# A change to a kernel

A Trainium2 kernel in raw Bass. Each change is traced through the code before it is run; then its result is given, and at the end why.

## The inputs

From the reference program:

~~~python
kernel_name = 'mk_cond_seq_d2_seqx_r4_d69f15'
~~~

The reference program's inputs, by name, type and shape:

~~~text
x: float32 [16, 256, 256]
cond_1024: float32 [16, 256]
condB_cfgscale: float32 [16]
L0_cond_norm_in_w: float32 [256]
L0_cond_pre_w: float32 [256, 256]
L0_cond_harm_w: float32 [256, 16]
L0_cond_harm_b: float32 [256]
L0_cond_style_w: float32 [256, 256]
L0_cond_merge_w: float32 [256, 512]
L0_cond_merge_b: float32 [256]
L0_cond_ffn_w1: float32 [1024, 256]
L0_cond_ffn_b1: float32 [1024]
L0_cond_ffn_w2: float32 [256, 1024]
L0_cond_ffn_b2: float32 [256]
L0_cond_norm_out_w: float32 [256]
L1_cond_W_ada: float32 [256, 256]
L1_cond_b_ada: float32 [256]
L1_cond_ln1_g: float32 [256]
L1_cond_ln1_b: float32 [256]
L1_cond_Wqkv: float32 [3072, 256]
L1_cond_qn_g: float32 [64]
L1_cond_qn_b: float32 [64]
L1_cond_kn_g: float32 [64]
L1_cond_kn_b: float32 [64]
L1_cond_Wout: float32 [256, 1024]
L1_cond_mlp_g: float32 [256]
L1_cond_mlp_b: float32 [256]
L1_cond_Wgate: float32 [8, 256]
L1_cond_fc1s: float32 [8, 1024, 256]
L1_cond_b1s: float32 [8, 1024]
L1_cond_fc2s: float32 [8, 256, 1024]
L1_cond_b2s: float32 [8, 256]
~~~

## The kernel

This version passes the check below. Parts that the changes do not touch are left out, as marked.

~~~python
from contextlib import ExitStack
import numpy as np
import concourse.bass as bass
from concourse import mybir
F32 = mybir.dt.float32
F32R = mybir.dt.float32r
I32 = mybir.dt.int32
U32 = mybir.dt.uint32
ALU = mybir.AluOpType
ACT = mybir.ActivationFunctionType
AX = mybir.AxisListType.X
P = 128
NB, T, D = 16, 256, 256
TT, KT = T // P, D // P
# ... lines 15 to 18 left out
H, HD = 16, 64
HW = H * HD
# ... lines 21 to 26 left out
def live(b):
    return not isinstance(b, int) or 0 <= b < NB
def wait(eng, sem, per, b, n):
    if n <= 0:
        b, n = b - 1, n + per
    if live(b):
        eng.wait_ge(sem, b * per + n)
class Links:
    def __init__(self, eng, sem):
        self.eng, self.sem, self.base, self.n = eng, sem, 0, 0
    def __call__(self, ins):
        ins.then_inc(self.sem, 1)
        self.n += 1
        self.eng.wait_ge(self.sem, self.base + self.n)
    def settle(self):
        self.eng.wait_ge(self.sem, self.base + self.n)
# ... lines 43 to 46 left out
        self.before = self.base + self.n
# ... lines 48 to 52 left out
def rsqrt_op(nc, k, v, y, t):
# ... lines 54 to 56 left out
    if k == 1:
        return vec.tensor_scalar(y.bitcast(I32), t.bitcast(I32), -1.0, float(MAGIC), ALU.mult, ALU.add)
# ... lines 59 to 62 left out
    return vec.scalar_tensor_tensor(y, t, 1.5, y, ALU.add, ALU.mult)
def moments_op(nc, k, stats, mean, var, d):
    vec = nc.vector
    if k == 0:
        return vec.tensor_tensor(d, stats[:, :, 1], stats[:, :, 4], ALU.subtract)
    if k == 1:
        return vec.tensor_tensor(mean, stats[:, :, 1], stats[:, :, 4], ALU.add)
    if k == 2:
        return vec.tensor_tensor(var, stats[:, :, 2], stats[:, :, 5], ALU.add)
# ... lines 72 to 75 left out
    if k == 5:
        return vec.tensor_scalar(var, var, 1.0 / D, LN_EPS, ALU.mult, ALU.add)
    return vec.scalar_tensor_tensor(var, d, 0.25, var, ALU.mult, ALU.add)
# ... lines 79 to 96 left out
def build(nc, a, out):
    top = ExitStack()
    with top:
# ... lines 100 to 103 left out
        banks = [top.enter_context(nc.psum_tensor(f"bank{i}", [P, 512], F32)) for i in range(8)]
# ... lines 105 to 113 left out
        landing, center, wgate = sbuf(top, "landing", [P, 4, H // 2 * T]), sbuf(top, "center", [P, P]), sbuf(top, "wgate", [P, KT, E])
# ... lines 115 to 126 left out
        def load_attention(sp):
            for t, src in ((qk_raw, a["wqk"].rearrange("(m p) n -> p m n", p=P)), (center[:, :], a["center"]),
                           (v_raw, a["wv"].rearrange("(k p) n -> p k n", p=P)), (o_raw, a["wout"].rearrange("(k p) n -> p k n", p=P)),
                           (wgate[:, :, :], a["wgate"].rearrange("(k p) n -> p k n", p=P))):
                sp.dma_start(t, src).then_inc(att_loaded, 16)
# ... lines 132 to 140 left out
def first_block(nc, a, exponent, banks, ident, x1_rows, hbias, cols, target_rows, load_attention, weights, rows_of, sbuf, sems):
# ... lines 142 to 145 left out
    with s:
# ... lines 147 to 152 left out
        with ExitStack() as u:
# ... lines 154 to 169 left out
            def low_part(eng, i):
                hi, lo, at, n, _, _ = pieces[i]
                return eng.tensor_tensor(lo[:, :, :].rearrange("p k n -> p (k n)"), raw[:, at:at + n],
                                         hi[:, :, :].rearrange("p k n -> p (k n)").bitcast(F32), ALU.subtract)
            with nc.Block() as block:
                @block.sync
                def _(sp):
                    for t, src in ((ident[:, :], a["ident"]), (harm[:, :], a["harm"]), (harm_w[:, :], a["harm_w"]),
# ... lines 178 to 182 left out
                        sp.dma_start(t, src).then_inc(consts_in, 16)
# ... lines 184 to 188 left out
                def _(act):
                    for (_, _, at, n, src, k), arrived in zip(pieces, weights_in):
                        act.dma_start(raw[:, at:at + n].rearrange("p (k n) -> p k n", k=k),
                                      src.rearrange("(k p) n -> p k n", p=P)).then_inc(arrived, 16)
# ... lines 193 to 199 left out
                    for (hi, _, at, n, _, _), arrived in zip(pieces, weights_in):
                        act.wait_ge(arrived, 16)
                        nc.scalar.activation(hi[:, :, :].rearrange("p k n -> p (k n)"), raw[:, at:at + n], ACT.Copy).then_inc(hi_done, 1)
# ... lines 203 to 228 left out
                def _(dve):
# ... lines 230 to 240 left out
                    for m in range(KT):
                        link(nc.vector.tensor_scalar(hbias[:, m, :], banks[2][:, m * NB:(m + 1) * NB],
                                                     cols[:, LN1_B + m:LN1_B + m + 1], cols[:, B_ADA + m:B_ADA + m + 1],
                                                     ALU.add, ALU.add))
                    dve.wait_ge(harm_done, 1)
                    for t in range(TT):
                        last = nc.vector.tensor_tensor(gate[:, t, :], banks[1][:, t * D:(t + 1) * D], harm_b[:, :], ALU.add)
# ... lines 248 to 286 left out
        def at(t, step):
            return isinstance(t, int) and t == step
        def steps(eng, step, link=None, per=0):
            for t in range(FIRST, LOOP):
                step(t)
            with eng.Fori(0, LOOPS) as i:
# ... lines 293 to 299 left out
        with nc.Block() as block:
# ... lines 301 to 333 left out
            def _(pe):
                def transposes(bank, src):
                    for k in range(KT):
                        for t in range(TT):
                            last = nc.tensor.transpose(bank[:, k * T + t * P:k * T + (t + 1) * P], src[:, t, k * P:(k + 1) * P], ident[:, :])
# ... lines 339 to 388 left out
                def step(t):
                    old, now, nxt, far, new = t - 1, t, t + 1, t + 2, t + 3
# ... lines 391 to 401 left out
                    if live(old):
                        ffn2(old, 0)
                        ffn2(old, 1)
# ... lines 405 to 434 left out
            def _(act):
                def gelu(b, g):
# ... lines 437 to 444 left out
                    nc.scalar.activation(hid_h[:, 2 * g:2 * g + 2, :], hid[:, 2 * g:2 * g + 2, :], ACT.Copy).then_inc(hid_hi, 1)
                def squares(src, dead, to):
                    for i in range(TT):
                        last = nc.scalar.activation(dead[:, i, :], src[:, i, :], ACT.Square, accum_out=to[:, i:i + 1])
                    return last
                def weight_high(f):
                    act.wait_ge(centered, f + 1)
                    nc.scalar.activation(wq_h[:, f // 4, f % 4 * 512:(f % 4 + 1) * 512], wq_banks[f][:, :], ACT.Copy).then_inc(wq_hi, 1)
                def step(t):
# ... lines 454 to 461 left out
                    if live(new):
                        wait(act, xn_T, 1, new, 1)
                        wait(act, folded, 1, new - 1, 1)
                        for k in range(KT):
                            last = nc.scalar.activation(xnT[:, k, 0:T], xn_bank[:, k * T:(k + 1) * T], ACT.Copy,
# ... lines 467 to 472 left out
                    if live(far):
                        wait(act, xT_in, 16, far, 16)
                        wait(act, mrg_done, 1, nxt, 1)
                        nc.scalar.activation(xT_h[:, :, :], xT[:, :, :], ACT.Copy).then_inc(xT_hi, 1)
# ... lines 477 to 482 left out
                    if live(far):
                        wait(act, bl_T, 1, far, 1)
                        wait(act, mrg_done, 1, nxt, 1)
                        nc.scalar.activation(bl_h[:, :, :].rearrange("p k t -> p (k t)"), bl_bank[:, :], ACT.Copy).then_inc(bl_hi, 1)
                    if live(now):
                        gelu(now, 1)
                    if live(nxt):
                        wait(act, h_T, 1, nxt, 1)
                        wait(act, h_split, 1, now, 1)
                        for k in range(KT):
                            last = nc.scalar.activation(hT[:, k, :], hn_bank[:, k * T:(k + 1) * T], ACT.Copy,
# ... lines 494 to 507 left out
                    if at(t, NB - 3):
                        act.wait_ge(att_loaded, 80)
                        for k in range(KT):
                            nc.scalar.activation(wq_h[:, k, 2 * HW:], v_raw[:, k, :], ACT.Copy).then_inc(wv_hi, 1)
# ... lines 512 to 519 left out
            def _(pool):
                def hidden_low(b, g):
                    wait(pool, hid_hi, G1, b, g + 1)
                    nc.gpsimd.tensor_tensor(hid_l[:, 2 * g:2 * g + 2, :], hid[:, 2 * g:2 * g + 2, :],
                                            hid_h[:, 2 * g:2 * g + 2, :].bitcast(F32), ALU.subtract).then_inc(hid_lo, 1)
                nc.gpsimd.memset(exponent[:, :], -0.5).then_inc(exponent_set, 1)
                pool.wait_ge(exponent_set, 1)
                def step(t):
                    old, now, nxt, far, new, next_ = t - 1, t, t + 1, t + 2, t + 3, t + 4
                    if live(old):
                        hidden_low(old, G1 - 1)
# ... lines 531 to 541 left out
                    if live(old):
                        wait(pool, x_again_in, 16, old, 16)
                        wait(pool, x1_done, 1, old - 1, 1)
                        nc.gpsimd.tensor_tensor(x_b2[:, :, :], x_again[:, :, :], ffn_b2[:, :].unsqueeze(1).to_broadcast([P, TT, D]), ALU.add).then_inc(x_kept, 1)
                    if live(new):
                        wait(pool, padded, 1, new, 1)
                        nc.gpsimd.tensor_tensor(pair[:, :, :], xnT[:, :, 0:T + 2], xnT[:, :, 1:T + 3], ALU.add).then_inc(paired, 1)
                        wait(pool, paired, 1, new, 1)
                        wait(pool, fold_split, 1, new - 1, 1)
                        nc.gpsimd.tensor_tensor(fold[:, :, :], pair[:, :, 0:T], pair[:, :, 2:T + 2], ALU.add).then_inc(folded, 1)
# ... lines 552 to 555 left out
                    if live(far):
                        wait(pool, xT_hi, 1, far, 1)
                        nc.gpsimd.tensor_tensor(xT_l[:, :, :], xT[:, :, :], xT_h[:, :, :].bitcast(F32), ALU.subtract).then_inc(xT_lo, 1)
                    if at(t, NB):
                        pool.wait_ge(a_hi, 1)
                        nc.gpsimd.tensor_tensor(fold_l[:, :, :], fold[:, :, :], fold_h[:, :, :].bitcast(F32), ALU.subtract).then_inc(a_lo, 1)
# ... lines 562 to 566 left out
            def _(dve):
                link = Links(dve, links)
                def split(hi, lo, src):
                    link(nc.vector.tensor_copy(hi, src))
                    return nc.vector.tensor_tensor(lo, src, hi.bitcast(F32), ALU.subtract)
                def weight_low(f):
                    dve.wait_ge(wq_hi, f + 1)
                    hi = wq_h[:, f // 4, f % 4 * 512:(f % 4 + 1) * 512]
                    nc.vector.tensor_tensor(wq_l[:, f // 4, f % 4 * 512:(f % 4 + 1) * 512], wq_banks[f][:, :], hi.bitcast(F32), ALU.subtract).then_inc(wq_lo, 1)
                def step(t):
                    old, now, nxt, far, new, next_ = t - 1, t, t + 1, t + 2, t + 3, t + 4
                    if live(far):
# ... lines 579 to 584 left out
                        for i in range(TT):
                            last = nc.vector.tensor_tensor_reduce(out=junk[:, :], in0=gf[:, i, :], in1=trow_b[:, 0:D], scale=1.0,
                                                                  scalar=0.0, op0=ALU.mult, op1=ALU.add, accum_out=dots[:, i:i + 1])
# ... lines 588 to 592 left out
                    if at(t, NB - 1):
                        dve.wait_ge(spread_out, 1)
                        for n in range(TT):
                            nc.vector.tensor_scalar(x_t[:, n, :], x_t[:, n, :], moment[:, n, 0:1], rstd[:, n:n + 1], ALU.subtract, ALU.mult).then_inc(normed_x, 1)
# ... lines 597 to 602 left out
                    if live(nxt):
                        wait(dve, mrg_done, 1, nxt, 1)
                        wait(dve, hn_done, 1, nxt - 1, 1)
                        nc.vector.tensor_tensor(y[:, :, :], mrg_bank[:, :].rearrange("p (t d) -> p t d", t=TT),
                                                merge_b[:, :].unsqueeze(1).to_broadcast([P, TT, D]), ALU.add).then_inc(y_done, 1)
# ... lines 608 to 610 left out
                    if live(far):
# ... lines 612 to 614 left out
                        link(nc.vector.tensor_scalar(dots[:, :], dots[:, :], trow_b[:, D:D + 1], 1.0, ALU.mult, ALU.add))
                        link(nc.vector.tensor_scalar(mix[:, :], dots[:, :], trow_b[:, D + 1:D + 2], None, ALU.mult))
                        link(nc.vector.tensor_scalar(keep[:, :], mix[:, :], -1.0, 1.0, ALU.mult, ALU.add))
# ... lines 618 to 620 left out
                    if live(nxt):
                        wait(dve, y_squared, 1, nxt, 1)
                        nc.vector.tensor_scalar(y_sums[:, :], y_sums[:, :], 1.0 / D, RMS_EPS, ALU.mult, ALU.add).then_inc(y_ready, 1)
                    if live(far):
                        for i in range(TT):
                            last = nc.vector.scalar_tensor_tensor(blend[:, i, :], trow_b[:, 0:D], mix[:, i:i + 1], gfs[:, i, :], ALU.mult, ALU.add)
# ... lines 627 to 633 left out
                    if live(next_):
                        wait(dve, x_squared, 1, next_, 1)
                        nc.vector.tensor_scalar(x_sums[:, :], x_sums[:, :], 1.0 / D, RMS_EPS, ALU.mult, ALU.add).then_inc(x_ready, 1)
                    if live(far):
                        wait(dve, bl_hi, 1, far, 1)
                        wait(dve, mrg_done, 1, nxt, 1)
                        nc.vector.tensor_tensor(bl_l[:, :, :].rearrange("p k t -> p (k t)"), bl_bank[:, :],
                                                bl_h[:, :, :].rearrange("p k t -> p (k t)").bitcast(F32), ALU.subtract).then_inc(bl_lo, 1)
                    if live(old):
                        wait(dve, ffn2_done, TT, old, TT)
                        wait(dve, x_kept, 1, old, 1)
                        wait(dve, x1_out, 16, old - 1, 16)
                        nc.vector.tensor_tensor(x1[:, :, :], out_bank[:, :].rearrange("p (t d) -> p t d", t=TT), x_b2[:, :, :],
                                                ALU.add).then_inc(x1_done, 1)
# ... lines 648 to 657 left out
                    if at(t, NB - 2):
# ... lines 659 to 665 left out
                        nc.vector.tensor_scalar(var_eps[:, :], moment[:, :, 1], LN_EPS, None, ALU.add).then_inc(spread_in, 1)
                        for k in range(KT):
                            dve.wait_ge(wv_hi, k + 1)
                            nc.vector.tensor_tensor(wq_l[:, k, 2 * HW:], v_raw[:, k, :], wq_h[:, k, 2 * HW:].bitcast(F32), ALU.subtract)
                        weight_low(0)
                        weight_low(1)
                        nc.vector.tensor_scalar(cols[:, QN_G:QN_B + 1], cols[:, QN_G:QN_B + 1], -HD ** -0.5, None, ALU.mult).then_inc(q_scaled, 1)
# ... lines 673 to 681 left out
TR_FILLS = [("x2", 0, 1), ("gates", 0, 3), ("proj", 0, 4), ("qk", 0, 5), ("qk", 1, 6), ("qk", 2, 7), ("h", 0, 8), ("qk", 3, 9),
            ("proj", 1, 10), ("qk", 4, 11), ("qk", 5, 12), ("qk", 6, 13), ("qk", 7, 14)]
TR_LAG = {"h": 2, "proj": -1, "x2": -2, "gates": -2, "qk": 1}
TR_PER = {"h": 1, "proj": TT, "x2": 1, "gates": 1, "qk": 8}
PAIRS = H // 2
# ... lines 687 to 693 left out
OUT_STATS_PAIR, OUT_ROOT_PAIR, OUT_APPLY_PAIR = 7, 1, 2
X2_PAIR = 6
QKC = 4
def pair_at(t, s, lag, odd):
    return (t, s - lag, odd) if s >= lag else (t - 1, s - lag + PAIRS, 1 - odd)
def values_at(t, s, odd):
    if isinstance(t, int) and t == NB - 1:
        return [(t - 1, PAIRS - 1, 1 - odd)] if s == 0 else [(t, s - 2, odd)] if s > 1 else []
    return [pair_at(t, s, 1, odd)]
def taken_at(t, s, odd):
    if isinstance(t, int) and t == NB - 1:
        return [pair_at(t, s, 2, odd)] if s < 2 else [(t, s - 3, odd)] if s > 2 else []
    if isinstance(t, int) and t == NB:
        return [(t - 1, q, 1 - odd) for q in {0: (PAIRS - 3, PAIRS - 2), 2: (PAIRS - 1,)}.get(s, ())]
    return [pair_at(t, s, 2, odd)]
def chunks_at(t, s):
    if s < 0:
        t, s = t - 1, s + PAIRS
    return [(t + 2 if j < AHEAD else t + 1, j) for j in range(len(CHUNKS)) if CHUNK_PAIRS[j] == s]
def fill_at(t, i):
    if i < 0:
        t, i = t - 1, i + 2 * PAIRS
# ... lines 716 to 719 left out
def attention(nc, exponent, weights, rows_of, banks, ident, x1_rows, hbias, cols, x2_rows, logit, out, a, halves, sbuf, sems):
# ... lines 721 to 724 left out
    with s:
# ... lines 726 to 732 left out
        ssq = sbuf(s, "ssq", [P, TT, 2 * H])
        rq, rt = sbuf(s, "rq", [P, TT, 2 * H]), sbuf(s, "rt", [P, 2 * H])
# ... lines 735 to 740 left out
        o_h, o_l = ([sbuf(s, f"o_{p}{i}", [P, HW // P, T], F32R) for i in range(2)] for p in "hl")
        x2 = sbuf(s, "x2", [P, TT, D])
        proj = sbuf(s, "proj", [P, TT, D])
        x2T = proj
        ew_raw = sbuf(s, "ew_raw", [P, 512])
        ew_h, ew_l = (sbuf(s, f"ew_{p}", [P, 512], F32R) for p in "hl")
        tr, chunk_bank, score_bank, pT_bank, o_bank = banks[0], banks[1:3], banks[3:5], banks[5:7], banks[7]
        (x1_again_in, tr_proj, tr_x2, tr_gates, tr_qk, out_proj, out_x2, out_gates, out_qk,
         chunk_done, chunk_out, summed, rooted, normed, scored, lowest, exped, inverted, shared, pT_done, pT_act, pT_dve,
         pv_done, o_hi, o_lo, x2_done, x2_stored, ew_in, ew_hi, ew_lo, ew_stored, out_spread, out_root, out_normed, x2n_stored, wo_hi, wo_lo, links) = sems(
            s, "x1_again_in tr_proj tr_x2 tr_gates tr_qk out_proj out_x2 out_gates out_qk "
               "chunk_done chunk_out summed rooted normed scored lowest exped inverted shared pT_done pT_act pT_dve "
# ... lines 753 to 758 stand in the diff
            while True:
                at -= 1
                if at < 0:
                    at, t = at + len(TR_FILLS), t - 1
                    if isinstance(t, int) and t < -3:
                        return
                n, j, _ = TR_FILLS[at]
                b = t + TR_LAG[n]
                if live(b):
                    eng.wait_ge(drained[n], b * TR_PER[n] + j + 1)
                    return
        def steps(eng, step, link=None, per=0):
            for t in (-2, -1, 0, 1):
                step(t, t % 2)
            with eng.Fori(0, NB // 2 - 3) as i:
# ... lines 774 to 781 left out
        with nc.Block() as block:
            @block.sync
            def _(sp):
                def load_piece(b, c):
                    if c < 2:
                        src = a["fc1s"][bass.ds(b * P, P), c * 512:(c + 1) * 512]
                        dst = ew_raw[:, :]
                    else:
                        src = a["fc2s"][bass.ds(b * (4 * P) + (c - 2) * 2 * P, 2 * P), :].rearrange("(k p) n -> p k n", p=P)
                        dst = ew_raw[:, :].rearrange("p (k n) -> p k n", n=D)
                    sp.dma_start(dst, src).then_inc(ew_in, 16)
                def pieces(b, cs):
                    for c in cs:
                        if live(b):
                            wait(sp, ew_lo, 4, b, c + 1)
                            for n, part in enumerate((ew_h, ew_l)):
                                sp.dma_start(halves[c // 2 * 2 + n][bass.ds(b, 1), :, c % 2 * 512:(c % 2 + 1) * 512].rearrange("s p n -> p (s n)"),
                                             part[:, :].bitcast(F32)).then_inc(ew_stored, 16)
# ... lines 800 to 803 left out
                def step(t, odd):
# ... lines 805 to 810 left out
                    if live(b):
                        wait(sp, tr_x2, 1, b - 1, 1)
                        wait(sp, x2_stored, 16, b - 1, 16)
                        wait(sp, out_normed, TT, b - 1, TT)
                        sp.dma_start(x2[:, :, :], x1_rows[bass.ds(b * T, T), :].rearrange("(t p) d -> p t d", p=P)).then_inc(x1_again_in, 16)
                    pieces(t, (1,))
                    b = t + 3
                    if live(b):
                        wait(sp, tr_h, 1, b - 1, 1)
                        sp.dma_start(x1[:, :, :], x1_rows[bass.ds(b * T, T), :].rearrange("(t p) d -> p t d", p=P)).then_inc(x1_in, 16)
# ... lines 821 to 827 stand in the diff
                sp.wait_ge(x2_stored, 16 * NB)
                sp.wait_ge(x2n_stored, 16 * NB)
                sp.wait_ge(ew_stored, 128 * NB)
            @block.tensor
            def _(pe):
                def scores(t, s, odd):
                    if s == 0:
                        wait(pe, out_qk, 8, t, 8)
                    wait(pe, exped, H, t, 2 * s)
                    for n in range(TT):
                        for side in range(2):
                            r = slice(side * HD, (side + 1) * HD)
                            mm = nc.tensor.matmul(score_bank[side][:, n * T:(n + 1) * T], qT[odd][r, s, n * P:(n + 1) * P],
# ... lines 841 to 843 left out
                def transposes(b, q):
                    if isinstance(b, int) and b == NB - 1:
                        wait(pe, pT_act, PAIRS, b, q)
                        wait(pe, pT_dve, PAIRS, b, q)
                    for side in range(2):
                        wait(pe, shared, H, b, 2 * q + side + 1)
                        for m in range(TT):
                            for n in range(TT):
                                last = nc.tensor.transpose(pT_bank[side][:, m * T + n * P:m * T + (n + 1) * P],
                                                           prob[q % 2 * 2 + side][:, n, m * P:(m + 1) * P], ident[:, :])
                        last.then_inc(pT_done, 1)
# ... lines 855 to 867 stand in the diff
                    wait(pe, o_lo, PAIRS, b, PAIRS)
                    if first(b):
                        pe.wait_ge(wo_lo, 1)
                    tr_free(pe, t, "proj", n)
                    product(nc, tr[:, 0:D], lambda k: (o_h[its][:, k, n * P:(n + 1) * P], o_l[its][:, k, n * P:(n + 1) * P]),
                            lambda k: (wo_h[:, k, :], wo_l[:, k, :]), range(HW // P)).then_inc(tr_proj, 1)
                def project_last(ks, its):
                    for n in range(TT):
                        for k in ks:
                            if n == 0:
# ... lines 878 to 884 stand in the diff
                def chunk(b, j):
                    n, c = CHUNKS[j]
                    if j == 0:
                        wait(pe, a_hi, 1, b, 1)
                        wait(pe, a_lo, 1, b, 1)
                    wait(pe, chunk_out, 12, b, j - 1)
                    product(nc, chunk_bank[j % 2][:, :],
                            lambda k: (a_h[:, k, n * P:(n + 1) * P], a_l[:, k, n * P:(n + 1) * P]),
                            lambda k: (wq_h[:, k, c * 512:(c + 1) * 512], wq_l[:, k, c * 512:(c + 1) * 512]),
                            range(KT)).then_inc(chunk_done, 1)
                def fill(t, i):
                    b, name, j = fill_at(t, i)
                    if name in (None, "proj") or not live(b) or name == "h" and first(b):
                        return
                    if name == "h":
                        wait(pe, normed_x, TT, b, TT)
# ... lines 901 to 907 stand in the diff
                    if name == "h":
                        for k in range(KT):
                            for n in range(TT):
                                last = nc.tensor.transpose(tr[:, k * T + n * P:k * T + (n + 1) * P], x1[:, n, k * P:(k + 1) * P], ident[:, :])
                        last.then_inc(tr_h, 1)
                    if name == "qk":
                        for m in range(4):
                            last = nc.tensor.transpose(tr[:, m * P:(m + 1) * P], raw[:, j, m * P:(m + 1) * P], ident[:, :])
                        last.then_inc(tr_qk, 1)
                    if name == "x2":
                        for k in range(KT):
                            for n in range(TT):
                                last = nc.tensor.transpose(tr[:, k * T + n * P:k * T + (n + 1) * P], x2[:, n, k * P:(k + 1) * P], ident[:, :])
                        last.then_inc(tr_x2, 1)
                    if name == "gates":
                        for n in range(TT):
                            for k in range(KT):
                                last = nc.tensor.matmul(tr[:, n * E:(n + 1) * E], x2T[:, k, n * P:(n + 1) * P], wgate[:, k, :],
                                                        start=(k == 0), stop=(k == KT - 1))
                        last.then_inc(tr_gates, 1)
                def finish(t, its):
# ... lines 929 to 934 stand in the diff
                    project_last((PAIRS - 2,), its)
                    project_last((PAIRS - 1,), its)
                def step(t, odd):
                    if isinstance(t, int) and t == NB:
                        finish(t, 1 - odd)
                        return
                    for s in range(PAIRS):
                        b, q, _ = pair_at(t, s, 1, odd)
# ... lines 943 to 951 left out
                        if name == "proj" and live(c):
                            project(t, c, n, 1 - odd)
                        for b, q, its in values_at(t, s, odd):
                            if live(b):
                                values(b, q, its)
# ... lines 957 to 959 left out
            def _(act):
                def exps(t, s):
                    for side in range(2):
                        at = s % 2 * 2 + side
                        wait(act, lowest, H, t, 2 * s + side + 1)
                        wait(act, pT_done, H, t, 2 * s + side - 3)
                        for n in range(TT):
                            last = nc.scalar.activation(prob[at][:, n, :], score_bank[side][:, n * T:(n + 1) * T], ACT.Exp,
                                                        bias=shift[:, at, n:n + 1], scale=-1.0, accum_out=denom[:, at, n:n + 1])
                        last.then_inc(exped, 1)
                def empty(b, name, j, its):
                    if name is None or not live(b) or name == "h" and first(b):
                        return
                    if name == "h":
                        wait(act, tr_h, 1, b, 1)
                        wait(act, a_lo, 1, b - 1, 1)
                        for k in range(KT):
                            last = nc.scalar.activation(aT[:, k, :], tr[:, k * T:(k + 1) * T], ACT.Identity,
                                                        bias=hbias[:, k, bass.ds(b, 1)], scale=cols[:, LN1_G + k:LN1_G + k + 1])
                        last.then_inc(out_h, 1)
                    if name == "qk":
                        wait(act, tr_qk, 8, b, j + 1)
                        if isinstance(b, int) and b == 1:
                            act.wait_ge(wo_lo, 1)
                        dst, g = (qT, QN_G) if j % 4 < 2 else (kT, KN_G)
# ... lines 985 to 995 stand in the diff
                    if name == "gates":
                        wait(act, tr_gates, 1, b, 1)
                        nc.scalar.activation(logit[:, bass.ds(b * TT, TT), :], tr[:, 0:TT * E].rearrange("p (n e) -> p n e", n=TT), ACT.Copy).then_inc(out_gates, 1)
                def chunk(b, j, odd):
                    n, c = CHUNKS[j]
                    wait(act, chunk_done, 12, b, j + 1)
                    if c < QKC:
                        e = n * QKC + c
                        wait(act, tr_qk, 8, b - 1, e + 1)
                        nc.scalar.activation(raw[:, e, :], chunk_bank[j % 2][:, :], ACT.Copy)
                        wait(act, summed, 8, b, e - 1)
                        nc.scalar.activation(raw_sq[e % 2][:, :], chunk_bank[j % 2][:, :], ACT.Square).then_inc(chunk_out, 1)
                    else:
                        wait(act, pv_done, PAIRS, b - 2, PAIRS)
                        nc.scalar.activation(v[1 - odd][:, n, (c - QKC) * 512:(c - QKC + 1) * 512], chunk_bank[j % 2][:, :], ACT.Copy).then_inc(chunk_out, 1)
                nc.scalar.activation(flat(wo_h[:, :, :]), flat(o_raw), ACT.Copy).then_inc(wo_hi, 1)
                def step(t, odd):
                    for s in range(PAIRS):
                        for b, q, its in taken_at(t, s, odd):
                            if live(b):
# ... lines 1016 to 1022 stand in the diff
                        b, q, _ = pair_at(t, s, 1, odd)
                        if live(b):
                            wait(act, pT_done, H, b, 2 * q + 1)
                            wait(act, pv_done, PAIRS, b, q - 1)
                            nc.scalar.activation(pT[q % 2 * 2][:, :, :].rearrange("p m n -> p (m n)"), pT_bank[0][:, :], ACT.Copy).then_inc(pT_act, 1)
                        if fill_at(t, 2 * s)[1] != "proj":
                            empty(*fill_at(t, 2 * s), 1 - odd)
                        for c, j in chunks_at(t, s):
                            if live(c):
                                chunk(c, j, odd)
                        if fill_at(t, 2 * s)[1] == "proj":
                            empty(*fill_at(t, 2 * s), 1 - odd)
                        if live(t) and s % 2 == 0:
                            wait(act, ew_in, 64, t, 16 * (s // 2 + 1))
                            wait(act, ew_stored, 128, t, 32 * (s // 2))
                            nc.scalar.activation(ew_h[:, :], ew_raw[:, :], ACT.Copy).then_inc(ew_hi, 1)
                steps(act, step)
            @block.gpsimd
            def _(pool):
                def norm(b, i):
                    for n in range(TT):
                        c = i - NORM_SLOT[n]
                        if live(b) and 0 <= c < QKC:
                            if c == 0:
                                wait(pool, rooted, TT, b, n + 1)
                            part = raw[:, n * QKC + c, :].rearrange("p (h d) -> p h d", h=8)
                            nc.gpsimd.tensor_tensor(part, part, rq[:, n, c * 8:(c + 1) * 8].unsqueeze(2).to_broadcast([P, 8, HD]), ALU.mult).then_inc(normed, 1)
                def divide(t, s, side):
                    at = s % 2 * 2 + side
                    wait(pool, inverted, H, t, 2 * s + side + 1)
                    nc.gpsimd.tensor_tensor(prob[at][:, :, :], prob[at][:, :, :], share[:, at, :].unsqueeze(2).to_broadcast([P, TT, T]),
                                            ALU.mult).then_inc(shared, 1)
                pool.wait_ge(wo_hi, 1)
                nc.gpsimd.tensor_tensor(flat(wo_l[:, :, :]), flat(o_raw), flat(wo_h[:, :, :]).bitcast(F32), ALU.subtract).then_inc(wo_lo, 1)
                def step(t, odd):
                    far, new, old = t + 2, t + 1, t - 1
                    for s in range(PAIRS):
                        norm(new, 2 * s)
                        if live(t - 2) and s == OUT_ROOT_PAIR:
                            wait(pool, out_spread, 1, t - 2, 1)
                            nc.gpsimd.tensor_tensor(out_rstd[:, :], out_var[:, :], exponent[:, :].to_broadcast([P, TT]), ALU.pow).then_inc(out_root, 1)
# ... lines 1064 to 1070 stand in the diff
                        if live(t):
                            divide(t, s, 0)
                        if live(far) and not first(far) and s == SPLIT_PAIR:
                            wait(pool, a_hi, 1, far, 1)
                            wait(pool, chunk_done, 12, far - 1, 12)
                            nc.gpsimd.tensor_tensor(a_l[:, :, :], aT[:, :, :], a_h[:, :, :].bitcast(F32), ALU.subtract).then_inc(a_lo, 1)
                        if live(t):
                            divide(t, s, 1)
                        norm(new, 2 * s + 1)
                steps(pool, step)
            @block.vector
            def _(dve):
                link = Links(dve, links)
                def chains(t, i, spot):
                    new, next_ = t + 1, t + 3
                    for n in range(TT):
                        k = (i - SUM_SLOT[n]) * SPOTS + spot
                        if live(new) and 0 <= k <= RSQRT_OPS:
                            if k == 0:
                                wait(dve, summed, 8, new, (n + 1) * QKC)
                                link.note(nc.vector.tensor_scalar(ssq[:, n, :], ssq[:, n, :], 1.0 / HD, LN_EPS, ALU.mult, ALU.add))
# ... lines 1092 to 1103 left out
                        link.note(nc.vector.bn_aggr(moment[:, k, :], stats[:, k, :]))
                    if live(next_) and k == TT:
                        link.settle()
                        nc.vector.tensor_scalar(var_eps[:, :], moment[:, :, 1], LN_EPS, None, ALU.add).then_inc(spread_in, 1)
                    k = spot if i == APPLY_SLOT else -1
                    if live(next_) and 0 <= k < TT:
                        wait(dve, spread_out, 1, next_, 1)
                        nc.vector.tensor_scalar(x1[:, k, :], x1[:, k, :], moment[:, k, 0:1], rstd[:, k:k + 1], ALU.subtract, ALU.mult).then_inc(normed_x, 1)
# ... lines 1112 to 1118 stand in the diff
                        elif part <= 2 * TT:
                            n = part - TT - 1
                            link.note(nc.vector.bn_aggr(out_moment[:, n, :], out_stats[:, n, :]))
# ... lines 1122 to 1128 stand in the diff
                                                ALU.subtract, ALU.mult).then_inc(out_normed, 1)
                def total(b, j):
                    n, c = CHUNKS[j]
                    if live(b) and c < QKC:
                        wait(dve, chunk_out, 12, b, j + 1)
                        nc.vector.tensor_reduce(ssq[:, n, c * 8:(c + 1) * 8], raw_sq[c % 2][:, :].rearrange("p (h d) -> p h d", h=8), AX, ALU.add).then_inc(summed, 1)
                def lowest_of(t, s, side):
                    wait(dve, scored, H, t, 2 * s + side + 1)
                    nc.vector.tensor_reduce(shift[:, s % 2 * 2 + side, :], score_bank[side][:, :].rearrange("p (n m) -> p n m", n=TT), AX, ALU.min).then_inc(lowest, 1)
                def invert(t, s, side):
                    at = s % 2 * 2 + side
                    wait(dve, exped, H, t, 2 * s + side + 1)
                    wait(dve, shared, H, t, 2 * s + side - 3)
                    nc.vector.reciprocal(share[:, at, :], denom[:, at, :]).then_inc(inverted, 1)
                def step(t, odd):
                    far = t + 2
                    for s in range(PAIRS):
                        i = 2 * s
                        before = chunks_at(t, s - 1)
                        if live(t):
                            lowest_of(t, s, 0)
                            lowest_of(t, s, 1)
# ... lines 1151 to 1157 stand in the diff
                        if live(b):
                            wait(dve, pT_done, H, b, 2 * q + 2)
                            wait(dve, pv_done, PAIRS, b, q - 1)
                            nc.vector.tensor_copy(pT[q % 2 * 2 + 1][:, :, :].rearrange("p m n -> p (m n)"), pT_bank[1][:, :]).then_inc(pT_dve, 1)
                        chains(t, i, 0)
                        chains(t, i, 1)
                        for part in range(TT + 1):
                            out_norm(t, s, part)
# ... lines 1166 to 1172 left out
                        if s == OUT_STATS_PAIR:
                            for part in range(TT + 1, 2 * TT + 2):
                                out_norm(t, s, part)
# ... lines 1176 to 1186 left out
                        if live(t) and s % 2 == 1:
                            wait(dve, ew_hi, 4, t, s // 2 + 1)
                            wait(dve, ew_stored, 128, t, 32 * (s // 2))
                            nc.vector.tensor_tensor(ew_l[:, :], ew_raw[:, :], ew_h[:, :].bitcast(F32), ALU.subtract).then_inc(ew_lo, 1)
                steps(dve, step, link, LINKS_ATTENTION)
LINKS_ATTENTION = 60
def experts(nc, a, halves, banks, ident, cols, x2_rows, logit, out, sbuf, sems):
    s = ExitStack()
    with s:
# ... lines 1196 to 1207 left out
        def load_weights(sp, arrived, tiles, parts, e, odd):
            for w, src in zip(tiles, parts):
                sp.dma_start(w[odd][:, :, :].rearrange("p k n -> p (k n)").bitcast(F32).rearrange("p (s c) -> p s c", s=2),
                             src[bass.ds(e * 2, 2), :, :].rearrange("s p c -> p s c")).then_inc(arrived[odd], 16)
# ... lines 1212 to 1215 left out
        with ExitStack() as u:
# ... lines 1217 to 1232 left out
            (loaded, centred, exped, gated, tr_gates, counted, totalled, masked, tr_masks, masks_out, tiles_before, spread_before, ranked,
# ... lines 1234 to 1236 left out
            with nc.Block() as block:
                @block.sync
                def _(sp):
                    for t, src in ((tables[:, :], a["tables"]), (steps32[:, :], a["counts"][:, 0:32]), (steps16[:, :], a["counts"][:, 36 + TILES:52 + TILES]),
                                   (quarter[:, :], a["counts"][:, 32:36]), (token[:, :], a["counts"][:, 36:36 + TILES])):
                        sp.dma_start(t, src).then_inc(loaded, 16)
# ... lines 1243 to 1248 left out
                def _(act):
                    act.wait_ge(centred, 1)
                    nc.scalar.activation(gates[:, :, :], gates[:, :, :], ACT.Exp).then_inc(exped, 1)
# ... lines 1252 to 1279 left out
                def _(dve):
# ... lines 1281 to 1284 left out
                    vec.tensor_tensor(gates[:, :, :], logit[:, :, :], wide(peak), ALU.subtract).then_inc(centred, 1)
                    dve.wait_ge(exped, 1)
                    link(vec.tensor_reduce(denom[:, :], gates[:, :, :], AX, ALU.add))
# ... lines 1288 to 1291 left out
                    vec.tensor_tensor(gate_l[:, :, :], gates[:, :, :], gate_h[:, :, :].bitcast(F32), ALU.subtract)
# ... lines 1293 to 1305 left out
                    with dve.Fori(0, DIGITS // TURN) as i:
                        link.enter(i, 4 * TURN)
                        for n in range(TURN):
                            if n:
                                link.settle()
                            for k in range(1, 4):
                                last = vec.tensor_scalar(junk[:, k - 1, :], by_expert[:, :], trial[:, k:k + 1].bitcast(F32), None, ALU.is_ge, ALU.add,
# ... lines 1313 to 1323 left out
                    for n, (m, test) in enumerate(((above, ALU.is_gt), (tied, ALU.is_equal))):
                        for i in range(2):
                            last = vec.tensor_scalar(m[:, i * P:(i + 1) * P], by_expert[:, i * P:(i + 1) * P], prefix[:, 0:1], None, test, ALU.add,
# ... lines 1327 to 1337 left out
                    vec.scalar_tensor_tensor(flat(tied_at), banks[5][:, 0:2 * P], float(-TOKENS), flat(tied_in), ALU.add, ALU.mult)
                    dve.wait_ge(ranked, 2)
                    link(vec.scalar_tensor_tensor(flat(above_at), banks[4][:, 0:2 * P], float(-TOKENS), flat(above_b), ALU.add, ALU.mult))
                    link(vec.tensor_tensor(flat(slot_i), flat(above_at), flat(tied_at), ALU.add))
# ... lines 1342 to 1366 left out
        def there(e):
            return not isinstance(e, int) or 0 <= e < E
        def first(e):
            return isinstance(e, int) and e == 0
        def wait_e(eng, sem, per, e, n):
            if n <= 0:
                e, n = e - 1, n + per
            if there(e):
                eng.wait_ge(sem, e * per + n)
        def steps(eng, step, link=None, per=0):
            for t in range(-3, 1):
                step(t, t % 2)
            with eng.Fori(0, (E - 3) // 2) as i:
# ... lines 1380 to 1387 left out
        with nc.Block() as block:
            @block.sync
            def _(sp):
                def step(t, odd):
                    e = t + 2
                    if there(t) and there(e):
                        if not isinstance(e, int):
# ... lines 1395 to 1449 left out
            def _(act):
                def step(t, odd):
                    new = t + 1
                    if there(t):
                        act.wait_ge(b1_in, 16)
                        for m in range(G2):
# ... lines 1456 to 1461 left out
                            nc.scalar.activation(hid_h[:, m, :], hid[:, m, :], ACT.Copy).then_inc(hid_hi, 1)
# ... lines 1463 to 1471 left out
            def _(pool):
                holds = Links(pool, held)
                def hold():
                    pool.wait_ge(held, holds.base + holds.n)
                    nc.gpsimd.tensor_tensor(idle[:, 1:2], idle[:, 0:1], idle[:, 0:1], ALU.add).then_inc(held, 1)
# ... lines 1477 to 1479 left out
                def step(t, odd):
# ... lines 1481 to 1488 left out
                    if there(t):
                        wait_e(pool, scattered, 16 * CC, t - 1, 16 * CC)
                        for c in range(CC):
                            wait_e(pool, y_done, CC, t, c + 1)
                            hold()
                            nc.gpsimd.indirect_dma_start(out=out, out_offset=bass.IndirectOffsetOnAxis(ap=index[odd][:, c:c + 1], axis=0),
                                                         in_=yw[:, c, :], in_offset=None, compute_op=ALU.add).then_inc(scattered, 16)
# ... lines 1496 to 1498 left out
            def _(dve):
                link = Links(dve, links)
                vec = nc.vector
                def weigh(t, c, odd):
# ... lines 1503 to 1506 left out
                    link(vec.tensor_tensor(y[:, c:c + 1, :], fc2_bank[c // 2][:, c % 2 * D:(c % 2 + 1) * D].unsqueeze(1), b2[:, bass.ds(t, 1), :], ALU.add))
                    vec.tensor_scalar(yw[:, c, :], y[:, c, :], share[odd][:, c:c + 1], None, ALU.mult).then_inc(y_done, 1)
                def step(t, odd):
                    new, later, latest = t + 1, t + 2, t + 3
                    for m in range(G2):
                        if there(t):
                            wait_e(dve, hid_hi, G2, t, m + 1)
                            wait_e(dve, fc2_done, CC, t - 1, CC)
                            vec.tensor_tensor(hid_l[:, m, :], hid[:, m, :], hid_h[:, m, :].bitcast(F32), ALU.subtract).then_inc(hid_lo, 1)
# ... lines 1516 to 1525 left out
                    if there(later):
# ... lines 1527 to 1530 left out
                        link(vec.tensor_reduce(fields[:, :, :].rearrange("p f c -> p (f c)"), picked[:, :, :], AX, ALU.add))
                        link(vec.tensor_tensor(next_share[:, :], fields[:, 1, :], fields[:, 2, :], ALU.add))
                        vec.tensor_copy(next_index[:, :], fields[:, 0, :]).then_inc(indexed, 1)
                    if there(new):
# ... lines 1535 to 1537 left out
                        vec.tensor_tensor(g_l[:, :, :], gT[:, :, :], g_h[:, :, :].bitcast(F32), ALU.subtract).then_inc(g_split, 1)
# ... lines 1539 to 1565 left out
def laid_out(v):
# ... lines 1567 to 1579 left out
    return {
# ... lines 1581 to 1592 left out
        "center": np.kron(np.eye(2), np.eye(HD) - np.ones((HD, HD)) / HD).astype(np.float32),
# ... lines 1594 to 1610 left out
~~~

## The check

Each version is built for the chip and then run in the instruction-level simulator with its race detector on. The run must end, and the outputs must be finite and agree with the reference within bounds. A version can fail by a data race, a semaphore race, a deadlock, NaN or inf, wrong values, a read of memory that it has not written, or a refusal by the build. The simulator fills memory that was never written with NaN and refuses most reads of bytes that still belong to an earlier tile.

## Change 1, to the kernel above

~~~diff
--- before.py
+++ after.py
@@ -753,6 +753,16 @@
                "pv_done o_hi o_lo x2_done x2_stored ew_in ew_hi ew_lo ew_stored out_spread out_root out_normed x2n_stored wo_hi wo_lo att_links")
         def first(b):
             return isinstance(b, int) and b == 0
+        last_proj = chunk_bank[0], score_bank[0]
+        def closing(b):
+            return isinstance(b, int) and b == NB - 1
+        def values_bank(b, q):
+            return chunk_bank[1] if closing(b) and q % 2 else o_bank
+        def wait_x2(eng, b):
+            if closing(b):
+                wait(eng, out_proj, TT, b, TT)
+            else:
+                wait(eng, x2_done, 1, b, 1)
         drained = {"h": out_h, "proj": out_proj, "x2": out_x2, "gates": out_gates, "qk": out_qk}
         def tr_free(eng, t, name, j):
             at = [f[:2] for f in TR_FILLS].index((name, j))
@@ -821,7 +831,7 @@
                     pieces(t, (2,))
                     b = t - 1
                     if live(b):
-                        wait(sp, x2_done, 1, b, 1)
+                        wait_x2(sp, b)
                         sp.dma_start(out[bass.ds(b * T, T), :].rearrange("(t p) d -> p t d", p=P), x2[:, :, :]).then_inc(x2_stored, 16)
                     pieces(t, (3,))
                 steps(sp, step)
@@ -855,13 +865,13 @@
                 def values(b, q, its):
                     wait(pe, pT_act, PAIRS, b, q + 1)
                     wait(pe, pT_dve, PAIRS, b, q + 1)
-                    wait(pe, o_lo, PAIRS, b, q)
+                    wait(pe, o_lo, PAIRS, b, max(q - 1, 0) if closing(b) else q)
                     if q == 0:
                         wait(pe, chunk_out, 12, b, 12)
                     for m in range(TT):
                         for side in range(2):
                             h = 2 * q + side
-                            last = nc.tensor.matmul(o_bank[side * HD:(side + 1) * HD, 0:T], v[its][:, m, h * HD:(h + 1) * HD],
+                            last = nc.tensor.matmul(values_bank(b, q)[side * HD:(side + 1) * HD, 0:T], v[its][:, m, h * HD:(h + 1) * HD],
                                                     pT[q % 2 * 2 + side][:, m, :], start=(m == 0), stop=(m == TT - 1))
                     last.then_inc(pv_done, 1)
                 def project(t, b, n, its):
@@ -878,7 +888,7 @@
                                 wait(pe, o_lo, PAIRS, NB - 1, k + 1)
                             oh, ol = (o[its][:, k, n * P:(n + 1) * P] for o in (o_h, o_l))
                             for i, (l, r) in enumerate(((oh, wo_h), (oh, wo_l), (ol, wo_h))):
-                                last = nc.tensor.matmul(chunk_bank[n][:, 0:D], l, r[:, k, :], start=(k == 0 and i == 0),
+                                last = nc.tensor.matmul(last_proj[n][:, 0:D], l, r[:, k, :], start=(k == 0 and i == 0),
                                                         stop=(k == PAIRS - 1 and i == 2))
                         if k == PAIRS - 1:
                             last.then_inc(tr_proj, 1)
@@ -901,7 +911,7 @@
                     if name == "qk":
                         wait(pe, normed, 8, b, j + 1)
                     if name == "x2":
-                        wait(pe, x2_done, 1, b, 1)
+                        wait_x2(pe, b)
                     if name == "gates":
                         wait(pe, out_x2, 1, b, 1)
                     tr_free(pe, t, name, j)
@@ -929,6 +939,7 @@
                     fill(t, 1)
                     values(t - 1, PAIRS - 2, its)
                     transposes(t - 1, PAIRS - 1)
+                    wait(pe, exped, H, t - 1, H)
                     project_last(range(PAIRS - 2), its)
                     fill(t, 3)
                     values(t - 1, PAIRS - 1, its)
@@ -985,11 +996,10 @@
                         nc.scalar.activation(dst[its][:, j % 2 * 4:j % 2 * 4 + 4, j // 4 * P:(j // 4 + 1) * P],
                                              tr[:, :].rearrange("p (m n) -> p m n", m=4), ACT.Identity,
                                              bias=cols[:, g + 1:g + 2], scale=cols[:, g:g + 1]).then_inc(out_qk, 1)
-                    if name == "proj":
+                    if name == "proj" and not closing(b):
                         wait(act, tr_proj, TT, b, j + 1)
                         wait(act, tr_gates, 1, b - 1, 1)
-                        src = chunk_bank[j] if isinstance(b, int) and b == NB - 1 else tr
-                        nc.scalar.activation(proj[:, j, :], src[:, 0:D], ACT.Copy).then_inc(out_proj, 1)
+                        nc.scalar.activation(proj[:, j, :], tr[:, 0:D], ACT.Copy).then_inc(out_proj, 1)
                     if name == "x2":
                         wait(act, tr_x2, 1, b, 1)
                         nc.scalar.activation(x2T[:, :, :].rearrange("p k n -> p (k n)"), tr[:, :], ACT.Copy).then_inc(out_x2, 1)
@@ -1016,7 +1026,7 @@
                                 wait(act, pv_done, PAIRS, b, q + 1)
                                 if q == 0:
                                     wait(act, tr_proj, TT, b - 2, TT)
-                                nc.scalar.activation(o_h[its][:, q, :], o_bank[:, 0:T], ACT.Copy).then_inc(o_hi, 1)
+                                nc.scalar.activation(o_h[its][:, q, :], values_bank(b, q)[:, 0:T], ACT.Copy).then_inc(o_hi, 1)
                         empty(*fill_at(t, 2 * s - 1), 1 - odd)
                         if live(t):
                             exps(t, s)
@@ -1064,7 +1074,7 @@
                         if live(t + 3) and s == ROOT_PAIR:
                             wait(pool, spread_in, 1, t + 3, 1)
                             nc.gpsimd.tensor_tensor(rstd[:, :], var_eps[:, :], exponent[:, :].to_broadcast([P, TT]), ALU.pow).then_inc(spread_out, 1)
-                        if live(old) and s == X2_PAIR:
+                        if live(old) and not closing(old) and s == X2_PAIR:
                             wait(pool, out_proj, TT, old, TT)
                             wait(pool, x1_again_in, 16, old, 16)
                             nc.gpsimd.tensor_tensor(x2[:, :, :], proj[:, :, :], x2[:, :, :], ALU.add).then_inc(x2_done, 1)
@@ -1112,7 +1122,7 @@
                 def out_norm(t, s, part):
                     if s == OUT_STATS_PAIR and live(t - 1):
                         if part < TT:
-                            wait(dve, x2_done, 1, t - 1, 1)
+                            wait_x2(dve, t - 1)
                             link.note(nc.vector.bn_stats(out_stats[:, part, :], x2[:, part, :]))
                         elif part == TT:
                             link.settle()
@@ -1122,7 +1132,7 @@
                         else:
                             link.settle()
                             nc.vector.tensor_scalar(out_var[:, :], out_moment[:, :, 1], LN_EPS, None, ALU.add).then_inc(out_spread, 1)
-                    if s == OUT_APPLY_PAIR and live(t - 2) and part < TT:
+                    if s == (1 if closing(t - 1) else OUT_APPLY_PAIR) and live(t - 2) and part < TT:
                         wait(dve, out_root, 1, t - 2, 1)
                         wait(dve, x2n_stored, 16, t - 3, 16)
                         nc.vector.tensor_scalar(x2n[:, part, :], x2[:, part, :], out_moment[:, part, 0:1], out_rstd[:, part:part + 1],
@@ -1151,7 +1161,12 @@
                         for b, q, its in taken_at(t, s, odd):
                             if live(b):
                                 wait(dve, o_hi, PAIRS, b, q + 1)
-                                nc.vector.tensor_tensor(o_l[its][:, q, :], o_bank[:, 0:T], o_h[its][:, q, :].bitcast(F32), ALU.subtract).then_inc(o_lo, 1)
+                                nc.vector.tensor_tensor(o_l[its][:, q, :], values_bank(b, q)[:, 0:T], o_h[its][:, q, :].bitcast(F32), ALU.subtract).then_inc(o_lo, 1)
+                        if closing(t - 1) and s == 3:
+                            wait(dve, x1_again_in, 16, t - 1, 16)
+                            for n in range(TT):
+                                wait(dve, tr_proj, TT, t - 1, n + 1)
+                                nc.vector.tensor_tensor(x2[:, n, :], last_proj[n][:, 0:D], x2[:, n, :], ALU.add).then_inc(out_proj, 1)
                         if live(t):
                             invert(t, s, 0)
                         b, q, _ = pair_at(t, s, 1, odd)
~~~

### Trace

1. The diff, hunk by hunk.
 - Helpers: `last_proj` = `chunk_bank[0]` (banks[1]) and `score_bank[0]` (banks[3]). `closing(b)` is int 15. `values_bank` sends odd pairs of block 15 to `chunk_bank[1]` (banks[2]), the rest to `o_bank` (banks[7]). `wait_x2` selects `out_proj` or `x2_done`.
 - SP store of `x2`: `wait_x2`.
 - PE `values`: the `o_lo` wait is relaxed to q-1 for block 15, and the bank changes.
 - PE `project_last`: destination `last_proj[n]`.
 - PE `fill` x2: `wait_x2`.
 - PE `finish`: a wait on all `exped` of t-1.
 - ACT `empty`: no proj evacuation for block 15, and its two waits go with it.
 - ACT `o_hi`: reads `values_bank`.
 - Pool: no x2 add for block 15.
 - DVE `out_norm`: `wait_x2`; the apply pair is 1 instead of 2 when t-1 is 15.
 - DVE `step`: `o_l` reads `values_bank`; at t=16, s=3 two adds into `x2`, each incrementing `out_proj`.

2. `values` for block 15. q=0 and q=1 give n=0, so `wait` turns into `o_lo` >= 14*8+8 = 120: block 14 is fully drained. q=2 waits for 121, so pair 0 has left `o_bank`; q=3 waits for 122, so pair 1 has left `chunk_bank[1]`; q=7 waits for 126, so pair 5 has left. Each bank alternates by parity, and `o_lo` follows `o_hi` on each pair, so both readers are done. Is `chunk_bank[1]` free of chunks at q=1? `if q == 0: wait(pe, chunk_out, 12, b, 12)` demands 192, the last chunk of all. That closes it.

3. `project_last` banks. `chunk_bank[0]` is free by the same wait. `score_bank[0]` was last read by DVE `lowest_of` and ACT `exps`; `exps` waits `lowest`, and the new `wait(pe, exped, H, t - 1, H)` asks for 256 at t=16, before the first `project_last`. No scores follow, since block 16 is not live. Closed. Odd values of pair 7 use banks[2], apart from both.

4. DVE adds. `tensor_tensor(x2[:, n, :], last_proj[n][:, 0:D], x2[:, n, :])` has one PSUM input, one SBUF input and an SBUF output, all fp32 and [128, 256]. By the Trainium skill's page on PSUM, VectorE may take one PSUM tensor input, so this is legal. `tr_proj` reaches 31 and 32 on the last matmul of each n; the two n use different banks, so reading banks[1] beside writes to banks[3] does not collide.

5. Does the add see the loaded rows? It waits `x1_again_in` >= 256. SP's load of block 15 waits `tr_x2` of 14 (PE at t=16, fill 1), `x2_stored` of 14 and `out_normed` of 14, now made by DVE at t=16, s=1. That needs `out_root`, issued by Pool at t=16, s=1, after DVE's `out_spread` at t=15, s=7. DVE reaches s=3 only after s=1, so no cycle forms here.

6. Readers of the new `x2`: the SP store, DVE stats and PE x2 transpose all wait `out_proj` >= 32, which is the second DVE add; DVE's apply at t=17 comes after its stats. Closed for `x2` itself.

7. `out_proj` now has two incrementing engines: ACT for 1 to 30, DVE for 31 and 32. Can a wait for 30 be met by a DVE increment? PE at t=16, fill 1 goes through `tr_free`: it walks back past unlive qk entries of t=15 to ("proj", 1) with b=14, so it waits `out_proj` >= 30. `wait_x2(pe, 14)` also follows Pool's own wait for 30. `project_last` comes after on PE, and DVE's adds wait its `tr_proj`. The order holds, so no semaphore race shows.

8. The removed ACT evacuation also carried order. What did `out_proj` of block 15 stand for? `drained["proj"]` is `out_proj`, used by `tr_free` to say that bank `tr` (banks[0]) may be overwritten. At t=17, PE's x2 fill of block 15 starts at index 0 and walks back into t=16: the qk entries have b=17, unlive; h has b=18, unlive; ("proj", 1) has b=15, live. It waits `out_proj` >= 32 and returns.

9. What last used `tr` before that? `project_last` writes `last_proj`, never `tr`. The previous occupant is the gates result of block 14, from `fill(t, 3)` at t=16. ACT drains it in `empty`: `nc.scalar.activation(logit..., tr[:, 0:TT * E]..., ACT.Copy).then_inc(out_gates, 1)`, called from `empty(*fill_at(t, 2 * s - 1), ...)` at s=2.

10. Before the change, ACT's proj copies of block 15 (slots 4 and 10) followed that gates copy on ACT's own queue, so `out_proj` >= 32 implied that `tr` had been read; the Trainium skill's page on TensorE gives ScalarE a strict FIFO. Now 31 and 32 come from DVE.

11. Is there another path from the ACT gates copy to PE at t=17? DVE at t=16 waits on ACT's `o_hi`: pairs 5 and 6 at s=0 and pair 7 at s=2. In ACT's step at s=2 the `taken_at` loop with `o_hi` comes before `empty(*fill_at(t, 2 * s - 1), ...)`, so `o_hi` = 128 is raised before the gates copy. `pT_act` of pair 7 is at s=0, earlier still. `x1_again_in` hangs on `tr_x2`, `x2_stored` and `out_normed`, none of which follows `out_gates`. `tr_proj` comes from PE, which waits `o_lo` and `exped`, all earlier than the gates copy.

12. PE's other waits in that fill are `wait_x2(pe, 15)`, again `out_proj` >= 32. Nothing there waits `out_gates` = 15. The part of PE's step in lines 943 to 951 is left out, but the printed `fill` owns the wait on `tr`, and its scan stops at proj. So the x2 transposes of block 15 write banks[0] with no order against ACT's read of the same bank, columns 0 to 2E included. In time the copy is likely finished, since PE and DVE still have to do the last product and adds, so the values would probably be right; the missing order remains on every schedule.

13. `x2T` shares `proj`. Is ACT's write of `x2T` for block 15 ordered after PE's gates matmuls of 14? It waits `tr_x2` = 16, raised by a later PE transpose; the Trainium skill says matmuls complete in program order. Closed.

14. Weighing: the bank plan for values and the last projection is sound, the counts balance and no deadlock is visible. The fault is the ordering of `tr` at t=17: `out_proj` formerly covered ACT's gates read, and now does not. A race detector working from order should report an ACT read against a PE write in banks[0]. The forecast is a data race; a pass would need an unseen wait or a detector that goes by actual overlap.

Verdict before the run: it fails with a data race (chance of passing: 22 in 100).

### Result

The version failed with a data race.

~~~text
PsumBankConflict: PSUM bank conflict (core 0): PE WRITE(bank0) and the earlier Activation READ(bank0) both use PSUM bank 0, partitions 0-31, and nothing orders them: the earlier instruction is Activation instruction #1781 and engine PE is only synchronized with Activation instructions through #1780.
Prior Instruction I-8583 : ACT Activation wait:S[tr_gates]>=15 out=[dt.float32@logit_set+224:[[256, 128], [1, 16]]] in=[dt.float32@bank0_set:[[512, 128], [1, 16]], 0, 1, 0] func=ActivationFunctionType.Copy  update:S[out_gates]++1
Current Instruction I-6703 :  PE Matmult wait:S[out_proj]>=32 out=[dt.float32@bank0_set:[[512, 128], [1, 128]]] in=[dt.float32@ident_set:[[128, 128], [1, 128]], dt.float32@x2_set:[[512, 128], [1, 128]]] start_tensor_calc=True stop_tensor_calc=True is_transpose=True tile_size=(128, 128) tile_position=(0, 0) 
~~~

## Trying a fix

Steps 8 to 12 found it. The message's earlier READ is the gates copy of block 14 (`tr_gates` >= 15), and the PE WRITE is an x2 transpose of block 15 behind `out_proj` >= 32, now raised by DVE. `tr_free` must pass over the closing proj, which never occupies `tr`, and reach `out_gates`.

~~~diff
--- before.py
+++ after.py
@@ -775,5 +775,5 @@
                 n, j, _ = TR_FILLS[at]
                 b = t + TR_LAG[n]
-                if live(b):
+                if live(b) and not (n == "proj" and closing(b)):
                     eng.wait_ge(drained[n], b * TR_PER[n] + j + 1)
                     return
~~~

From the x2 fill at t=17 the scan now passes both proj entries of block 15 and stops at ("gates", 0), b=14: `out_gates` >= 15, the increment of the very ACT read reported. `wait_x2` still demands `out_proj` >= 32. The gates copy depends only on earlier PE work, so no cycle appears. Other scans stop at nearer live entries. A second fault hidden behind the first, in the changed banks or in the final block's norm, is the remaining risk; a pass is likely. Chance of passing: 87 in 100.

The patched version passed the check.

The run confirms that the added order suffices in the simulator; the patched version was not run on a chip. The patch cures the fault: the skipped entry never stood for a use of `tr`, and the scan now reaches the real last reader of the bank before that fill. It gives up only the overlap that was the fault. A wait on `out_gates` before DVE's adds would also serve, but would put the adds behind a copy that they do not need.

## Why change 1 failed

Two engines that use the same PSUM bank and partitions need an order between them, and the message states that this pair has none. Where such accesses overlap, the hardware raises an error and data can come out wrong. Before the change, ACT's own queue put the gates copy ahead of the increments that PE waited for. Whether a chip would overlap here is unclear: PE's last products and two DVE adds come before the transpose, but none of them waits for the copy.

The trace in hindsight. The forecast was right, and steps 8 to 12 decided it. Step 8 is false in one detail: the walk in `TR_FILLS` does not meet "h has b=18, unlive" before it stops. Backwards it passes the four `qk` entries 7 to 4 and then stops at ("proj", 1). Only the patched version's scan goes on past h.

Step 12 guessed that the values would probably be right; the run stopped at the conflict and does not show it. The result settles the doubt in step 14 about an unseen wait and about a detector that goes only by overlap. The pass of the patched version shows no second fault behind the first.

To carry over. When the instruction that raises a drain count moves from one engine to another, list every earlier access on the old engine's queue that the count also covered, and check that each waiter still has an order against those that conflict with what it does next.
